# A change to a kernel

A Trainium2 kernel in Tile. Each change is traced through the code before it is run; then its result is given, and at the end why.

## The inputs

From the reference program:

~~~python
kernel_name = 'mk_decoder_preln_d1_seqx_r4_2af991'
~~~

The reference program's inputs, by name, type and shape:

~~~text
x: float32 [4, 512, 512]
ctx_2048: float32 [4, 64, 512]
L0_attn_Wq: float32 [2048, 512]
L0_attn_Wk: float32 [2048, 512]
L0_attn_Wv: float32 [2048, 512]
L0_attn_Wa: float32 [16, 512]
L0_attn_Wb: float32 [16, 512]
L0_attn_Wg: float32 [2048, 512]
L0_attn_Wo: float32 [512, 2048]
L0_attn_cw_q: float32 [2048, 4]
L0_attn_cb_q: float32 [2048]
L0_attn_cw_k: float32 [2048, 4]
L0_attn_cb_k: float32 [2048]
L0_attn_cw_v: float32 [2048, 4]
L0_attn_cb_v: float32 [2048]
L0_attn_A_log: float32 [16]
L0_attn_dt_bias: float32 [16]
L0_attn_norm_w: float32 [2048]
L0_xattn_Wq: float32 [512, 512]
L0_xattn_bq: float32 [512]
L0_xattn_Wkv: float32 [512, 1024]
L0_xattn_bkv: float32 [1024]
L0_xattn_Wp: float32 [512, 512]
L0_xattn_bp: float32 [512]
L0_ffn_ln1_w: float32 [512]
L0_ffn_ln2_w: float32 [512]
L0_ffn_wq: float32 [512, 2048]
L0_ffn_wk: float32 [512, 512]
L0_ffn_wv: float32 [512, 512]
L0_ffn_wo: float32 [2048, 512]
L0_ffn_qnorm_w: float32 [2048]
L0_ffn_knorm_w: float32 [512]
L0_ffn_router_w: float32 [512, 8]
L0_ffn_router_bias: float32 [8]
L0_ffn_wg: float32 [8, 512, 256]
L0_ffn_wu: float32 [8, 512, 256]
L0_ffn_wd: float32 [8, 256, 512]
~~~

## The kernel

This version passes the check below. Parts that the changes do not touch are left out, as marked.

~~~python
from contextlib import ExitStack
import numpy as np
import concourse.bass as bass
import concourse.tile as tile
from concourse import mybir
from concourse._compat import with_exitstack
F32 = mybir.dt.float32
AF = mybir.ActivationFunctionType
ALU = mybir.AluOpType
AX = mybir.AxisListType
PSUM = bass.MemoryType.PSUM
DRAM = bass.MemoryType.DRAM
P = 128
B, S, D = 4, 512, 512
NT = B * S // P
TB = S // P
KD = D // P
H1 = 16
HG = 2
NHG = H1 // HG
VD = H1 * P
M = 256
H2, HD2 = 16, 32
MAGIC = 1.5 * 2.0**23
H3, KV3, RD = 16, 4, 64
NE, NI = 8, 256
MASKED = -3.0e38
C_UP, C_LO, C_ONE, C_ID4, C_INV, N_TAB_A = 0, 1, 2, 3, 7, 15
C_ID, C_CAUSAL, C_ROPE, C_RANK, C_BEFORE, C_ONES, C_LIST, N_TAB = 0, 1, 2, 6, 7, 8, 9, 12
def _tables():
# ... lines 31 to 45 left out
    t[:, C_RANK, NE : 2 * NE] = np.arange(NE) * B * S
    t[:, C_RANK, 16 : 16 + NT] = c[:, :NT] * P + r
    t[:, C_RANK, 32:96] = np.arange(64)
    t[:, C_BEFORE] = r < c
# ... lines 50 to 55 left out
def row(ap, shape):
    return ap.partition_broadcast(shape[0])
@with_exitstack
def decoder(ctx: ExitStack, tc: tile.TileContext, a: dict, out: bass.AP):
# ... lines 60 to 62 left out
    const = ctx.enter_context(tc.tile_pool(name="const", bufs=1))
    tab = const.tile([P, C_LIST, P], F32, name="tab")
    nc.sync.dma_start(tab, a["tables"][:, 0:C_LIST, :])
    ident = tab[:, C_ID, :]
    mhalf = const.tile([P, 64], F32, name="mhalf")
    nc.vector.memset(mhalf, -0.5)
    def over(ap, n):
        return ap.unsqueeze(1).to_broadcast([P, n, ap.shape[1]])
    def along(ap, n):
        return ap.unsqueeze(2).to_broadcast([P, ap.shape[1], n])
    def rsqrt(dst, src, pool, add=0.0, mul=1.0):
        n = src.shape[1]
        t = pool.tile([P, 64], F32, name="rsq")
        nc.vector.tensor_scalar(t[:, :n], src, mul, add, ALU.mult, ALU.add)
        nc.gpsimd.tensor_tensor(dst, t[:, :n], mhalf[:, :n], ALU.pow)
    def layernorm(dst, src, pool):
        n = src.shape[1]
        mv = pool.tile([P, 4, 2], F32, name="ln_mv")
        for i in range(n):
            st = pool.tile([P, 6], F32, name="ln_st")
            nc.vector.bn_stats(st, src[:, i, :])
            nc.vector.bn_aggr(mv[:, i, :], st)
        rs = pool.tile([P, 4], F32, name="ln_rs")
        rsqrt(rs[:, :n], mv[:, :n, 1], pool, add=1e-5)
        for i in range(n):
            nc.vector.tensor_scalar(dst[:, i, :], src[:, i, :], mv[:, i, 0:1], rs[:, i : i + 1], ALU.subtract, ALU.mult)
    def chain(*gs):
        for g in gs:
            yield from g
    def run(*gs):
        for g in gs:
            for _ in g:
                pass
    def turns(*gs):
        gs = [(g, n) for g, n in gs if g is not None]
        while gs:
            left = []
            for g, n in gs:
                if all(next(g, gs) is not gs for _ in range(n)):
                    left.append((g, n))
            gs = left
            yield
    dram = ctx.enter_context(tc.tile_pool(name="dram", bufs=1, space=DRAM))
    x1d = dram.tile([NT, P, D], F32, name="x1d")
    with ExitStack() as st:
        keep = st.enter_context(tc.tile_pool(name="a_keep", bufs=1))
        wp = st.enter_context(tc.tile_pool(name="a_w", bufs=1))
        seq = st.enter_context(tc.tile_pool(name="a_seq", bufs=2))
        live = st.enter_context(tc.tile_pool(name="a_live", bufs=6))
        w2 = st.enter_context(tc.tile_pool(name="a_2", bufs=2))
        small = st.enter_context(tc.tile_pool(name="a_small", bufs=4))
        p_b = st.enter_context(tc.tile_pool(name="a_pb", bufs=4, space=PSUM))
        p_s = st.enter_context(tc.tile_pool(name="a_ps", bufs=2, space=PSUM))
        p_o = st.enter_context(tc.tile_pool(name="a_po", bufs=1, space=PSUM))
        tab_a = keep.tile([P, C_INV, P], F32, name="tab_a")
# ... lines 118 to 120 left out
        pp = keep.tile([P, 256], F32, name="pp")
# ... lines 122 to 125 left out
        wab = keep.tile([P, KD, 32], F32, name="wab")
        nc.sync.dma_start(wab, a["a_wab"])
        dtb = keep.tile([P, H1], F32, name="dtb")
        nc.sync.dma_start(dtb, row(a["a_dt"], [P, H1]))
        alog = keep.tile([P, H1], F32, name="alog")
        nc.sync.dma_start(alog, row(a["a_alog"], [P, H1]))
        nc.scalar.activation(alog, alog, AF.Exp)
        CH = 129 * P
        BLK = 32 * P + 32
        SLOTS = 3
        at_d = [dram.tile([HG * TB, CH], F32, name=f"at_d{n}") for n in range(SLOTS)]
        inv_d = [[dram.tile([HG * TB, CH], F32, name=f"{k}_d{n}") for k in "tx"] for n in range(2)]
        g_d = dram.tile([B, 2, H1 * TB, P], F32, name="g_d")
        r_d = [dram.tile([HG * TB, P], F32, name=f"r_d{n}") for n in range(SLOTS)]
        with tc.tile_pool(name="a_zero", bufs=1) as zp:
            zero = zp.tile([P, CH // P], F32, name="zero")
# ... lines 142 to 145 left out
        elim = [keep.tile([2 * HG * TB * 4] + s, F32, name=n) for n, s in (("iA", [32, 32]), ("iT", [32, 32]), ("iW", [256]))]
        Yd = [keep.tile([P, TB, 64], F32, name=f"Y{n}") for n in range(2)]
        for y in Yd:
            nc.gpsimd.memset(y, 0.0)
        def squares(d):
            return d[:, : P * P].rearrange("c (r t) -> r c t", r=P)
        def blocks(d):
            f = d.rearrange("c x -> (c x)").rearrange("(n x) -> n x", x=BLK)
            return f[:, : 32 * P].rearrange("n (r t) -> n r t", r=32)[:, :, 0:32]
        def chunks(t):
            return t.rearrange("p c j -> p (c j)")
        def scale(dst, src, by, p):
            for c in range(TB):
                nc.scalar.activation(dst[:, c, :], src[:, c, :], AF.Identity, scale=by[:, p * TB + c : p * TB + c + 1])
        seqs = {}
        def prologue(b):
            x = []
            for c in range(TB):
                t = w2.tile([P, D], F32, name="x_in")
# ... lines 165 to 169 left out
                if c == 0:
                    xnT = seq.tile([P, KD, S], F32, name="xnT")
                tp = p_b.tile([P, KD, P], F32, name="pb")
# ... lines 173 to 176 left out
            pab = p_b.tile([P, TB, 32], F32, name="pb")
# ... lines 178 to 180 left out
            g_a, lg, beta, gam, ngam, gend, gall = (seq.tile([P, H1, TB], F32, name=n) for n in ("g_a", "lg", "beta", "gam", "ngam", "gend", "gall"))
            nc.scalar.activation(beta, pab[:, :, 16:32].rearrange("p i h -> p h i"), AF.Sigmoid)
            nc.vector.tensor_tensor(g_a, pab[:, :, 0:16].rearrange("p i h -> p h i"), along(dtb, TB), ALU.add)
            y, z, w = (small.tile([P, H1, TB], F32, name=n, bufs=1) for n in ("sp_y", "sp_z", "sp_w"))
            nc.vector.scalar_tensor_tensor(y, g_a, -1.0, g_a, ALU.mult, ALU.min)
            nc.scalar.activation(y, y, AF.Exp)
            yield
# ... lines 188 to 197 left out
            nc.vector.tensor_scalar(y, y, 2.0, None, ALU.mult)
            nc.vector.scalar_tensor_tensor(y, g_a, 0.0, y, ALU.max, ALU.add)
            nc.vector.scalar_tensor_tensor(y, y, -1.0, along(alog, TB), ALU.mult, ALU.mult)
            nc.vector.tensor_scalar(lg, y, -200.0, None, ALU.max)
            yield
            lgf = lg.rearrange("p h i -> p (h i)")
            pg = p_b.tile([P, 3, H1 * TB], F32, name="pb")
            for n, m in enumerate((C_UP, C_LO, C_ONE)):
                nc.tensor.matmul(pg[:, n, :], tab_a[:, m, :], lgf, start=True, stop=True)
            for n, dst in enumerate((gam, gend, gall)):
                nc.scalar.activation(dst.rearrange("p h i -> p (h i)"), pg[:, n, :], AF.Exp)
            nc.vector.tensor_scalar(ngam, gam, -1.0, None, ALU.mult)
# ... lines 210 to 219 left out
            n2 = small.tile([P, H1, TB], mybir.dt.int32, name="n2", bufs=1)
# ... lines 221 to 224 left out
            tp = p_b.tile([H1 * TB, 2, P], F32, name="pb")
            nc.tensor.transpose(tp[:, 0, :], w.rearrange("p h i -> p (h i)"), ident)
            nc.tensor.transpose(tp[:, 1, :], gam.rearrange("p h i -> p (h i)"), ident)
            gr = small.tile([H1 * TB, 2, P], F32, name="gr", bufs=1)
# ... lines 229 to 236 left out
        def load_weights(m, *what):
            for n in what:
                if m < B * NHG:
                    t = wp.tile([P, KD, HG * P], F32, name=f"w{n}")
                    nc.sync.dma_start(t, a["a_w"][m % NHG][:, n])
                    weights[m, n] = t
        def conv(b, hg, p, m, wt, dst):
            h = hg * HG + p
            xnT = seqs[b][0]
            pj = p_b.tile([P, S], F32, name="pb")
# ... lines 247 to 254 left out
            ac = w2.tile([P, S], F32, name="cv", bufs=5)
# ... lines 256 to 264 left out
        def stage1(m):
# ... lines 266 to 269 left out
            def rows(n):
                ts = []
                for p in range(HG):
                    t = w2.tile([P, S], F32, name=f"row{n}")
                    nc.sync.dma_start(t, g_d[b, n, (hg * HG + p) * TB : (hg * HG + p + 1) * TB].rearrange("c t -> (c t)").partition_broadcast(P))
                    ts.append(t)
                return ts
            gb = rows(0)
            kT, kt = [], []
            ss = small.tile([P, HG * TB], F32, name="ss", bufs=2)
            for p in range(HG):
                t = live.tile([P, S], F32, name="kT")
# ... lines 282 to 285 left out
            for p in range(HG):
                tp = p_b.tile([P, TB, P], F32, name="pb")
                for c in range(TB):
                    nc.tensor.transpose(tp[:, c, :], kT[p][:, c * P : (c + 1) * P], ident)
                t = w2.tile([P, TB, P], F32, name="ktok")
                nc.scalar.copy(t, tp)
                kt.append(t)
                for c in range(TB):
                    junk = small.tile([P, P], F32, name="junk", bufs=2)
                    nc.scalar.activation(junk, tp[:, c, :], AF.Square, accum_out=ss[:, p * TB + c : p * TB + c + 1])
                yield
            rk, ee, ke = (small.tile([P, HG * TB], F32, name=n, bufs=2) for n in ("rk", "ee", "ke"))
            nr = small.tile([P, HG * TB], F32, name="nr", bufs=4)
# ... lines 299 to 306 left out
            for p in range(HG):
                e = w2.tile([P, TB, P], F32, name="em")
# ... lines 309 to 311 left out
            for p in range(HG):
                scale(em[p], em[p], ee, p)
                pk = p_b.tile([P, TB, P], F32, name="pb")
# ... lines 315 to 317 left out
                at = w2.tile([P, TB, P], F32, name="at")
# ... lines 319 to 324 left out
            for p in range(HG):
                q = w2.tile([P, S], F32, name="qh", bufs=2)
                yield from conv(b, hg, p, 0, wq, q)
                g = live.tile([P, S], F32, name="qg", bufs=4)
                nc.gpsimd.tensor_tensor(g, q, mb[p], ALU.mult)
                qg.append(g)
                t = w2.tile([P, S], F32, name="cv", bufs=5)
# ... lines 332 to 334 left out
                pq = p_b.tile([P, TB, P], F32, name="pb")
# ... lines 336 to 338 left out
                t = live.tile([P, TB, P], F32, name="pt", bufs=4)
# ... lines 340 to 343 left out
            pss = p_b.tile([P, HG * TB], F32, name="pb")
# ... lines 345 to 347 left out
            rq = small.tile([P, HG * TB], F32, name="rq", bufs=3)
# ... lines 349 to 352 left out
            for p in range(HG):
                t = live.tile([P, TB, P], F32, name="kdec", bufs=4)
# ... lines 355 to 360 left out
        def load_blocks(m):
            nb = HG * TB * 4
            A, T, W = (t[m % 2 * nb : (m % 2 + 1) * nb] for t in elim)
            nc.sync.dma_start(A, blocks(at_d[m % SLOTS]))
            inverses[m] = (A, T, W)
        def stage2_inverse(m):
            nb = HG * TB * 4
            A, T, W = inverses.pop(m)
            eng = nc.vector if m % 2 == 0 else nc.gpsimd
            ats = []
            for p in range(HG):
                cs = slice(p * TB, (p + 1) * TB)
                ao = w2.tile([P, TB, 2, 32], F32, name="ao", bufs=2)
                ah = w2.tile([P, TB, 64], F32, name="ah", bufs=2)
# ... lines 375 to 391 left out
            for p in range(HG):
                cs = slice(p * TB, (p + 1) * TB)
                t = w2.tile([P, TB, P], F32, name="T", bufs=2)
                x = w2.tile([P, TB, P], F32, name="X", bufs=4)
# ... lines 396 to 401 left out
        def stage2_values(m):
# ... lines 403 to 405 left out
            tp = p_b.tile([HG * TB, P], F32, name="pb")
            nc.tensor.transpose(tp, rq, ident)
            rr = small.tile([HG * TB, P], F32, name="rr", bufs=2)
# ... lines 409 to 411 left out
            for p in range(HG):
                t = yield from conv(b, hg, p, 2, wv, None)
                yield
                tp = p_b.tile([P, TB, P], F32, name="pb")
                for c in range(TB):
                    nc.tensor.transpose(tp[:, c, :], t[:, c * P : (c + 1) * P], ident)
                v = w2.tile([P, TB, P], F32, name="vn", bufs=4)
# ... lines 419 to 422 left out
            for p in range(HG):
                g = w2.tile([P, S], F32, name="gs", bufs=3)
# ... lines 425 to 428 left out
        def odd(t):
            return t.rearrange("p (b o j) -> p b o j", o=2, j=32)[:, :, 1, :]
        def even(t):
            return t.rearrange("p (b o j) -> p b o j", o=2, j=32)[:, :, 0, :]
        outs = {}
        def stage3(m):
# ... lines 435 to 439 left out
            for p in range(HG):
                py = p_b.tile([P, TB, 64], F32, name="pb")
# ... lines 442 to 446 left out
            for p in range(HG):
                pt_ = p_b.tile([P, TB, 32], F32, name="pb")
                for c in range(TB):
                    nc.tensor.matmul(pt_[0:32, c, :], Xs[p][:, c, 32:64], Yd[p][:, c, 0:32], start=True, stop=True)
                px = p_b.tile([P, TB, 64], F32, name="pb")
# ... lines 452 to 458 left out
            for p in range(HG):
                py = p_b.tile([P, TB, 64], F32, name="pb")
                for c in range(TB):
                    nc.tensor.matmul(py[64:128, c, :], ats[p][1][0:64, c, :], Ts[p][0:64, c, 0:64], start=True, stop=True)
                y = w2.tile([P, TB, 64], F32, name="Y6")
# ... lines 464 to 466 left out
            for p in range(HG):
                px = p_b.tile([P, TB, 64], F32, name="pb")
# ... lines 469 to 473 left out
            for p in range(HG):
                t = w2.tile([P, S], F32, name="rrow", bufs=2)
# ... lines 476 to 479 left out
            po = [p_o.tile([P, TB, P], F32, name=f"po{p}") for p in range(HG)]
            for c in range(TB):
                cs = slice(c * P, (c + 1) * P)
                rs = []
                for p in range(HG):
# ... lines 485 to 488 left out
                    pk = p_s.tile([P, P], F32, name="ps")
                    nc.tensor.matmul(pk, kT[p][:, cs], st_[p], start=True, stop=True)
                    r = small.tile([P, P], F32, name="r", bufs=3)
# ... lines 492 to 496 left out
                for p in range(HG):
                    pu = p_s.tile([P, P], F32, name="ps")
                    nc.tensor.matmul(pu, Xs[p][:, c, :], rs[p], start=True, stop=True)
                    u = small.tile([P, P], F32, name="u", bufs=4)
# ... lines 501 to 504 left out
                for p in range(HG):
                    h = hg * HG + p
                    if c < TB - 1:
                        pn = p_s.tile([P, P], F32, name="ps")
                        nc.tensor.matmul(pn, kd_[p][:, c, :], us[p], start=True, stop=True)
                        s_ = small.tile([P, P], F32, name="state", bufs=4)
# ... lines 511 to 522 left out
            if hg == 0:
                acc[b] = w2.tile([P, S], F32, name="acc", bufs=1)
            for p in range(HG):
                o_ = w2.tile([P, S], F32, name="og", bufs=2)
                nc.vector.scalar_tensor_tensor(o_, chunks(po[p]), nw[:, hg * HG + p : hg * HG + p + 1], gs[p], ALU.mult, ALU.mult)
                og.append(o_)
            for p in range(HG):
                sq = w2.tile([P, S], F32, name="cv", bufs=5)
# ... lines 531 to 538 left out
        def output(m):
            b, hg = divmod(m, NHG)
            og = outs.pop(m)
            wot = wp.tile([P, HG, D], F32, name="wot", bufs=2)
            nc.sync.dma_start(wot, a["a_wo"][hg])
            for c in range(TB):
                pw = p_b.tile([P, D], F32, name="pb")
                for p in range(HG):
                    nc.tensor.matmul(pw, og[p][:, c * P : (c + 1) * P], wot[:, p, :], start=p == 0, stop=p == HG - 1)
                if hg == 0:
                    xa[c] = w2.tile([P, D], F32, name="xa", bufs=4)
# ... lines 550 to 553 left out
            if hg == NHG - 1:
                pq = p_b.tile([P, TB], F32, name="pb")
                for c in range(TB):
                    nc.tensor.matmul(pq[:, c : c + 1], acc[b][:, c * P : (c + 1) * P], ones1, start=True, stop=True)
                rs = small.tile([P, TB], F32, name="a_rs")
                rsqrt(rs, pq, small, add=1e-6, mul=1.0 / VD)
                yield
                for c in range(TB):
                    xr = w2.tile([P, D], F32, name="x_in")
# ... lines 563 to 566 left out
        NP = B * NHG
# ... lines 568 to 570 left out
        for m in range(NP):
# ... lines 572 to 586 left out
            run(rest)
        run(output(NP - 1))
    x2d = dram.tile([NT, P, D], F32, name="x2d")
    x3d = dram.tile([NT, P, D], F32, name="x3d")
    CAP = B * S
    LISTS = NE * CAP + NE * P
    lists = dram.tile([LISTS, 2], F32, name="lists")
    nc.sync.dma_start(lists.rearrange("(p n) c -> p (n c)", p=P), a["tables"][:, C_LIST:N_TAB, :].rearrange("p a b -> p (a b)")[:, 0 : LISTS // P * 2])
    hd = dram.tile([CAP + P, D], F32, name="hd")
    acc = dram.tile([CAP + P, D], F32, name="acc")
    with ExitStack() as st:
        keep = st.enter_context(tc.tile_pool(name="b_keep", bufs=1))
        small = st.enter_context(tc.tile_pool(name="b_small", bufs=4))
        p_b = st.enter_context(tc.tile_pool(name="b_pb", bufs=3, space=PSUM))
        p_s = st.enter_context(tc.tile_pool(name="b_ps", bufs=2, space=PSUM))
        p_1 = st.enter_context(tc.tile_pool(name="b_p1", bufs=1, space=PSUM))
        wa = st.enter_context(tc.tile_pool(name="b_a", bufs=2))
        mid = st.enter_context(ExitStack())
        wq_ = mid.enter_context(tc.tile_pool(name="b_q", bufs=2))
        top = mid.enter_context(ExitStack())
        zero = wa.tile([P, 4, P], F32, name="eT", bufs=3).rearrange("p a b -> p (a b)")
# ... lines 608 to 610 left out
        x_keep = top.enter_context(tc.tile_pool(name="x_keep", bufs=1))
        wq = x_keep.tile([P, KD, D], F32, name="wq")
        nc.sync.dma_start(wq, a["b_wq"].rearrange("(k p) c -> p k c", p=P))
        wpj = x_keep.tile([P, KD, D], F32, name="wpj")
        nc.sync.dma_start(wpj, a["b_wp"].rearrange("(k p) c -> p k c", p=P))
        def rows(pool, n, src, w):
            t = pool.tile([P, w], F32, name=n)
            nc.sync.dma_start(t, row(a[src], [P, w]))
            return t
# ... lines 620 to 622 left out
        rw = keep.tile([P, KD, NE], F32, name="rw")
        nc.sync.dma_start(rw, a["d_rw"].rearrange("(k p) e -> p k e", p=P))
        prep = ExitStack()
        w1 = prep.enter_context(tc.tile_pool(name="b_1", bufs=1))
        w2 = prep.enter_context(tc.tile_pool(name="b_prep", bufs=1))
        wkv = w1.tile([P, KD, 2 * D], F32, name="wkv")
        nc.sync.dma_start(wkv, a["b_wkv"].rearrange("(k p) c -> p k c", p=P))
        bk = w1.tile([P, D], F32, name="bk")
        nc.sync.dma_start(bk, row(a["b_bk"], [P, D]))
        bv = w1.tile([P, KD], F32, name="bv")
        nc.sync.dma_start(bv, a["b_bv"])
        def transposed(src, pool, name, bufs=2):
            tp = p_b.tile([P, KD, P], F32, name="pb")
            for kd in range(KD):
                nc.tensor.transpose(tp[:, kd, :], src[:, kd * P : (kd + 1) * P], ident)
            t = pool.tile([P, KD, P], F32, name=name, bufs=bufs)
            nc.scalar.copy(t, tp)
            return t
        def quantised(dst, src, n, width):
            s = small.tile([P, H2], F32, name="fq_s")
            r = small.tile([P, H2], F32, name="fq_r")
            v = src.rearrange("p (n w) -> p n w", n=n)
            o = dst.rearrange("p (n w) -> p n w", n=n)
            nc.vector.tensor_reduce(s[:, :n], v, AX.X, ALU.max, apply_absolute_value=True)
            nc.vector.tensor_scalar(s[:, :n], s[:, :n], 1.0 / 127.0, 1e-8, ALU.mult, ALU.max)
            nc.vector.reciprocal(r[:, :n], s[:, :n])
            nc.vector.tensor_tensor(o, v, along(r[:, :n], width), ALU.mult)
            nc.vector.tensor_scalar(dst, dst, MAGIC, MAGIC, ALU.add, ALU.subtract)
            nc.vector.tensor_scalar(dst, dst, 127.0, -127.0, ALU.min, ALU.max)
            nc.gpsimd.tensor_tensor(o, o, along(s[:, :n], width), ALU.mult)
        ctxT = w1.tile([P, KD, M], F32, name="ctxT")
        for kt in range(2):
            c = w2.tile([P, D], F32, name="xn")
# ... lines 656 to 658 left out
        x_kT = x_keep.tile([P, KD, M], F32, name="x_kT")
        x_val = x_keep.tile([P, 2, D], F32, name="x_val")
        for kt in range(2):
            pk = p_b.tile([P, D], F32, name="pb")
            for kd in range(KD):
                nc.tensor.matmul(pk, ctxT[:, kd, kt * P : (kt + 1) * P], wkv[:, kd, 0:D], start=kd == 0, stop=kd == KD - 1)
            k = w2.tile([P, D], F32, name="xn")
            nc.vector.tensor_tensor(k, pk, bk, ALU.add)
            kq = w2.tile([P, D], F32, name="qq")
            quantised(kq, k, H2, HD2)
            t = transposed(kq, w2, "xT", bufs=1)
            nc.vector.tensor_copy(x_kT[:, :, kt * P : (kt + 1) * P], t)
        for c in range(KD):
            pv = p_b.tile([P, D], F32, name="pb")
            for kd in range(KD):
                nc.tensor.matmul(pv[:, :M], wkv[:, kd, D + c * P : D + (c + 1) * P], ctxT[:, kd, :], start=kd == 0, stop=kd == KD - 1)
            v = w2.tile([P, D], F32, name="xn")
            nc.vector.tensor_scalar(v[:, :M], pv[:, :M], bv[:, c : c + 1], None, ALU.add)
            vq = w2.tile([P, D], F32, name="qq")
            quantised(vq[:, :M], v[:, :M], 1, M)
            tp = p_b.tile([P, KD, P], F32, name="pb")
            for kt in range(2):
# ... lines 681 to 683 left out
        w2 = top.enter_context(tc.tile_pool(name="b_x", bufs=2))
        SC2 = 1.0 / P
        def rms(src, n, w2):
            ss = small.tile([P, 1], F32, name="rms_s")
            junk = w2.tile([P, D], F32, name="junk", bufs=1)
            nc.scalar.activation(junk, src, AF.Square, accum_out=ss)
            r = small.tile([P, 1], F32, name="rms_r")
            rsqrt(r, ss, small, add=1e-6, mul=1.0 / n)
            return r
        def rope(t, n, c):
            u = t.rearrange("p (h d) -> p h d", h=n)
            ang = tab[:, C_ROPE + c, :]
            t1 = wq_.tile([P, 4, RD], F32, name="rope_c")
            t2 = wq_.tile([P, 4, RD], F32, name="rope_s")
            hd = RD // 2
            nc.gpsimd.tensor_tensor(t2[:, :n, 0:hd], u[:, :, hd:RD], over(ang[:, RD : RD + hd], n), ALU.mult)
            nc.gpsimd.tensor_tensor(t2[:, :n, hd:RD], u[:, :, 0:hd], over(ang[:, RD + hd : 2 * RD], n), ALU.mult)
            nc.vector.tensor_tensor(t1[:, :n, :], u[:, :, 0:RD], over(ang[:, 0:RD], n), ALU.mult)
            nc.vector.tensor_tensor(u[:, :, 0:RD], t1[:, :n, :], t2[:, :n, :], ALU.add)
        def idle(n):
            for _ in range(n):
                yield
        hTs = {}
        def cross(i):
            xi = w2.tile([P, D], F32, name="xi")
            nc.sync.dma_start(xi, x1d[i])
            yield
            xn = w2.tile([P, D], F32, name="xn", bufs=1)
            layernorm(xn.unsqueeze(1), xi.unsqueeze(1), small)
            yield
            xT = transposed(xn, w2, "xT")
            yield
            pq = p_b.tile([P, D], F32, name="pb")
            for kd in range(KD):
                nc.tensor.matmul(pq, xT[:, kd, :], wq[:, kd, :], start=kd == 0, stop=kd == KD - 1)
            q = w2.tile([P, D], F32, name="xq", bufs=1)
            nc.vector.tensor_tensor(q, pq, bq, ALU.add)
            yield
            nc.scalar.mul(q, q, float(1.0 / np.sqrt(np.float32(HD2))))
            qq = w2.tile([P, D], F32, name="qq", bufs=1)
            quantised(qq, q, H2, HD2)
            yield
            yield
            qT = transposed(qq, w2, "x_qT", bufs=1)
            yield
            ssum = small.tile([P, H2], F32, name="ssum", bufs=2)
            pa = p_1.tile([P, D], F32, name="pa")
            def weighted(e, hs):
                tp = p_b.tile([P, 4, P], F32, name="pb")
                for n in range(2):
                    for kt in range(2):
                        nc.tensor.transpose(tp[:, 2 * n + kt, :], e[:, n, kt * P : (kt + 1) * P], ident)
                eT = w2.tile([P, 4, P], F32, name="x_eT")
                nc.vector.tensor_scalar(eT, tp, MAGIC, None, ALU.subtract)
                yield
                for n, h in enumerate(hs):
                    for kt in range(2):
                        nc.tensor.matmul(pa[:, h * HD2 : (h + 1) * HD2], eT[:, 2 * n + kt, :], x_val[:, kt, h * HD2 : (h + 1) * HD2], start=kt == 0, stop=kt == 1)
            before = None
            for n in range(0, H2, 2):
                hs = (n // 8 * 8 + n // 2 % 4, n // 8 * 8 + n // 2 % 4 + 4)
                ps = p_1.tile([P, 2, M], F32, name="x_ps")
                for m, h in enumerate(hs):
                    r = slice(h % 4 * HD2, (h % 4 + 1) * HD2)
                    nc.tensor.matmul(ps[:, m, :], qT[r, h // 4, :], x_kT[r, h // 4, :], start=True, stop=True)
                nm = small.tile([P, 2], F32, name="nm")
                nc.vector.tensor_reduce(nm, ps, AX.X, ALU.max, negate=True)
                e = w2.tile([P, 2, M], F32, name="x_e")
                for m, h in enumerate(hs):
                    nc.scalar.activation(e[:, m, :], ps[:, m, :], AF.Exp, bias=nm[:, m : m + 1], accum_out=ssum[:, h : h + 1])
                ef = e.rearrange("p n m -> p (n m)")
# ... lines 755 to 763 left out
            at = w2.tile([P, D], F32, name="xn", bufs=1)
            nc.vector.tensor_tensor(at.rearrange("p (h d) -> p h d", h=H2), pa.rearrange("p (h d) -> p h d", h=H2), along(ssum, HD2), ALU.mult)
            yield
            aT = transposed(at, w2, "xT")
            yield
            pw = p_b.tile([P, D], F32, name="pb")
            for kd in range(KD):
                nc.tensor.matmul(pw, aT[:, kd, :], wpj[:, kd, :], start=kd == 0, stop=kd == KD - 1)
            x2 = w2.tile([P, D], F32, name="x2", bufs=1)
            nc.vector.tensor_tensor(x2, pw, bp, ALU.add)
            nc.gpsimd.tensor_tensor(x2, x2, xi, ALU.add)
            nc.sync.dma_start(x2d[i], x2)
            yield
            x3 = w2.tile([P, D], F32, name="x3", bufs=1)
            layernorm(x3.unsqueeze(1), x2.unsqueeze(1), small)
            nc.sync.dma_start(x3d[i], x3)
            yield
            r = rms(x3, D, w2)
            h = w2.tile([P, D], F32, name="xn", bufs=1)
            nc.vector.scalar_tensor_tensor(h, x3, r, ln1, ALU.mult, ALU.mult)
            yield
            hTs[i] = transposed(h, wq_, "hT", bufs=2)
            yield
        kv, qs = {}, {}
        chunk_q = [(a["c_wk"], 0), (a["c_wv"], 0)] + [(a["c_wq"], g * D) for g in range(4)]
        ahead_q, ahead_o = [], []
        NQ, NO = 2 * len(chunk_q), H3 // 2
        def load_q():
            n = pieces[0] % NQ
            w, c0 = chunk_q[n // 2]
            if pieces[0] < NQ * NT:
                t = wq_.tile([P, KD // 2, D], F32, name="c_q", bufs=4)
                nc.sync.dma_start(t, w[n % 2 * (D // 2) : (n % 2 + 1) * (D // 2), c0 : c0 + D].rearrange("(k p) c -> p k c", p=P))
                ahead_q.append(t)
            pieces[0] += 1
        def load_o():
            n = pieces[1] % NO
            if pieces[1] < NO * NT:
                t = wa.tile([P, 2, D], F32, name="c_o", bufs=3)
                nc.sync.dma_start(t, a["c_wo"][n * 2 * P : (n + 1) * 2 * P].rearrange("(k p) c -> p k c", p=P))
                ahead_o.append(t)
            pieces[1] += 1
        pieces = [0, 0]
        for _ in range(4):
            load_q()
        for _ in range(3):
            load_o()
        def qkv(i):
            c = i % TB
            hT = hTs.pop(i)
            def project():
                pj = p_b.tile([P, D], F32, name="pb")
                for kd in range(KD):
                    if kd % 2 == 0:
                        w = ahead_q.pop(0)
                    nc.tensor.matmul(pj, hT[:, kd, :], w[:, kd % 2, :], start=kd == 0, stop=kd == KD - 1)
                    if kd % 2:
                        load_q()
                return pj
            def channels(t, dst):
                tp = p_b.tile([P, 4, P], F32, name="pb")
                for n in range(4):
                    nc.tensor.transpose(tp[:, n, :], t[:, n * P : (n + 1) * P], ident)
                nc.scalar.copy(dst, tp)
            kT, val = (wa.tile([P, KV3, P], F32, name=n, bufs=TB + 1) for n in ("kT", "val"))
            kv[i] = (kT, val)
            pk = project()
            rk = rms(pk, KV3 * P, wq_)
            kk = wq_.tile([P, KV3 * P], F32, name="kk", bufs=1)
            nc.vector.scalar_tensor_tensor(kk, pk, rk, kw, ALU.mult, ALU.mult)
            yield
            rope(kk, KV3, c)
            pv = project()
            nc.scalar.copy(val.rearrange("p g d -> p (g d)"), pv)
            yield
            channels(kk, kT)
            sq = small.tile([P, 4], F32, name="sq")
            before = None
            qT = []
            for g in range(4):
                pq = project()
                junk = wq_.tile([P, D], F32, name="junk", bufs=1)
                nc.scalar.activation(junk, pq, AF.Square, accum_out=sq[:, g : g + 1])
                q = wq_.tile([P, D], F32, name="q")
                nc.vector.tensor_tensor(q, pq, qw[:, g * D : (g + 1) * D], ALU.mult)
                rope(q, 4, c)
                yield
                if before is not None:
                    qT.append(wa.tile([P, 4, P], F32, name="qT", bufs=6))
                    channels(before, qT[-1])
                    yield
                before = q
            rq = small.tile([P, 1], F32, name="rq")
            nc.vector.tensor_reduce(rq, sq, AX.X, ALU.add)
            rsqrt(rq, rq, small, add=1e-6 / SC2, mul=1.0 / (H3 * P) / SC2)
            yield
            qT.append(wa.tile([P, 4, P], F32, name="qT", bufs=6))
            channels(before, qT[-1])
            qs[i] = (qT, rq)
        def attention(i):
            c = i % TB
            tiles = [kv[k] for k in range(i - c, i + 1)]
            nk = (c + 1) * P
            qT, rq = qs.pop(i)
            oT = wa.tile([P, H3, P], F32, name="oT", bufs=1)
            both = 2 if c < 2 else 1
            def scores(g, out):
                e = [wa.tile([P, S], F32, name="e", bufs=8) for _ in range(4)]
                es = small.tile([P, 4], F32, name="es")
                nm = small.tile([P, 4], F32, name="nm")
                for n in range(0, 4, both):
                    ps = p_s.tile([P, both, S // both], F32, name="ps")
                    for m in range(both):
                        for k, (kT, _) in enumerate(tiles):
                            nc.tensor.matmul(ps[:, m, k * P : (k + 1) * P], qT[g][:, n + m, :], kT[:, g, :], start=True, stop=True)
                    diag = ps[:, :, nk - P : nk]
                    nc.vector.tensor_tensor(diag, diag, over(tab[:, C_CAUSAL, :], both), ALU.add)
                    nc.vector.tensor_reduce(nm[:, n : n + both], ps[:, :, :nk], AX.X, ALU.max, negate=True)
                    nc.vector.tensor_scalar(nm[:, n : n + both], nm[:, n : n + both], rq, None, ALU.mult)
                    for m in range(both):
                        nc.scalar.activation(e[n + m][:, :nk], ps[:, m, :nk], AF.Exp, bias=nm[:, n + m : n + m + 1], scale=rq, accum_out=es[:, n + m : n + m + 1])
                    yield
                nc.vector.reciprocal(es, es)
                for n in range(4):
                    nc.vector.tensor_scalar(e[n][:, :nk], e[n][:, :nk], es[:, n : n + 1], None, ALU.mult)
                out.append(e)
                yield
            def values(g, e):
                po = p_1.tile([P, 4, P], F32, name="po")
                for k, (_, val) in enumerate(tiles):
                    tp = p_b.tile([P, 4, P], F32, name="pb")
                    for n in range(4):
                        nc.tensor.transpose(tp[:, n, :], e[n][:, k * P : (k + 1) * P], ident)
                    eT = wa.tile([P, 4, P], F32, name="eT", bufs=3)
                    nc.scalar.copy(eT, tp)
                    yield
                    nc.tensor.matmul(po, val[:, g, :], eT, start=k == 0, stop=k == c)
                nc.vector.tensor_copy(oT[:, 4 * g : 4 * g + 4, :], po)
                yield
            es = []
            yield from scores(0, es)
            for g in range(4):
                if g < 3:
                    yield from scores(g + 1, es)
                yield from values(g, es.pop(0))
            x3 = wa.tile([P, D], F32, name="x3_in")
            nc.sync.dma_start(x3, x3d[i])
            pw = p_1.tile([P, D], F32, name="po")
            for h in range(0, H3, 2):
                w = ahead_o.pop(0)
                for m in range(2):
                    nc.tensor.matmul(pw, oT[:, h + m, :], w[:, m, :], start=h + m == 0, stop=h + m == H3 - 1)
                load_o()
                if h % 4:
                    yield
            nc.vector.tensor_tensor(x3, pw, x3, ALU.add)
            xs[i] = x3
        xs = {}
        lgt = keep.tile([P, NT, NE], F32, name="lgt")
        count = keep.tile([P, NE], F32, name="count")
        nc.vector.memset(count, 0.0)
        token = tab[:, C_RANK, 16 : 16 + NT]
        rank_row, first_row = tab[:, C_RANK, 0:NE], tab[:, C_RANK, NE : 2 * NE]
        def rest_of(i):
            x1 = xs.pop(i)
            x2 = wa.tile([P, D], F32, name="x2_in", bufs=1)
            nc.sync.dma_start(x2, x2d[i])
            ss = small.tile([P, 1], F32, name="rms_s")
            h = wa.tile([P, D], F32, name="h2", bufs=1)
            nc.scalar.activation(h, x1, AF.Square, accum_out=ss)
            r = small.tile([P, 1], F32, name="rms_r")
            rsqrt(r, ss, small, add=1e-6, mul=1.0 / D)
            nc.vector.scalar_tensor_tensor(h, x1, r, ln2, ALU.mult, ALU.mult)
            nc.sync.dma_start(hd[i * P : (i + 1) * P], h)
            nc.gpsimd.tensor_tensor(x2, x2, x1, ALU.add)
            nc.sync.dma_start(acc[i * P : (i + 1) * P], x2)
            yield
            hT = transposed(h, wa, "eT", bufs=3)
            yield
            pl = p_b.tile([P, NE], F32, name="pb")
            for kd in range(KD):
                nc.tensor.matmul(pl, hT[:, kd, :], rw[:, kd, :], start=kd == 0, stop=kd == KD - 1)
            nc.vector.tensor_copy(lgt[:, i, :], pl)
            yield
        def route(i0, n):
            shape = [P, n, NE]
            flat = lambda t: t.rearrange("p n e -> p (n e)")
            sig, key, w = (small.tile(shape, F32, name=k, bufs=1) for k in ("r_sig", "r_key", "r_w"))
            hot = [small.tile(shape, F32, name=f"r_hot{k}", bufs=1) for k in range(2)]
            m = small.tile([P, n], F32, name="r_m", bufs=1)
            nc.scalar.activation(sig, lgt[:, i0 : i0 + n, :], AF.Sigmoid)
            nc.vector.tensor_tensor(key, sig, over(rb, n), ALU.add)
            for k in range(2):
                nc.vector.tensor_reduce(m, key, AX.X, ALU.max)
                nc.vector.tensor_tensor(hot[k], key, along(m, NE), ALU.is_equal)
                nc.vector.tensor_tensor(hot[k], hot[k], over(rank_row, n), ALU.mult)
                nc.vector.tensor_reduce(m, hot[k], AX.X, ALU.max)
                nc.vector.tensor_tensor(hot[k], hot[k], along(m, NE), ALU.is_equal)
                if k == 0:
                    nc.vector.scalar_tensor_tensor(key, hot[0], MASKED, key, ALU.mult, ALU.add)
            nc.vector.tensor_tensor(key, hot[0], hot[1], ALU.add)
            yield
            pl = p_b.tile([P, n + 1, NE], F32, name="pb")
            for t in range(n):
                nc.tensor.matmul(pl[:, t, :], tab[:, C_BEFORE, :], key[:, t, :], start=True, stop=t == 0)
                for u in range(t):
                    nc.tensor.matmul(pl[:, t, :], tab[:, C_ONES, :], key[:, u, :], start=False, stop=u == t - 1)
            for t in range(n):
                nc.tensor.matmul(pl[:, n, :], tab[:, C_ONES, :], key[:, t, :], start=t == 0, stop=t == n - 1)
            nc.vector.tensor_tensor(w, key, sig, ALU.mult)
            nc.vector.tensor_reduce(m, w, AX.X, ALU.add)
            nc.vector.reciprocal(m, m)
            nc.vector.tensor_tensor(w, w, along(m, NE), ALU.mult)
            base = small.tile([P, NE], F32, name="r_base", bufs=1)
            nc.vector.tensor_tensor(base, count, first_row, ALU.add)
            yield
            nc.vector.tensor_tensor(sig, pl[:, 0:n, :], over(base, n), ALU.add)
            nc.vector.tensor_tensor(count, count, pl[:, n, :], ALU.add)
            place = small.tile([P, n, 2], mybir.dt.int32, name="r_place", bufs=1)
            entry = small.tile([P, n, 2, 2], F32, name="r_entry", bufs=1)
            for k in range(2):
                nc.vector.tensor_tensor(key, hot[k], sig, ALU.mult)
                nc.vector.tensor_reduce(m, key, AX.X, ALU.add)
                nc.vector.tensor_copy(place[:, :, k], m)
                nc.vector.tensor_copy(entry[:, :, k, 0], token[:, i0 : i0 + n])
                nc.vector.tensor_tensor(key, hot[k], w, ALU.mult)
                nc.vector.tensor_reduce(entry[:, :, k, 1], key, AX.X, ALU.add)
            for t in range(n):
                for k in range(2):
                    nc.gpsimd.indirect_dma_start(
                        lists[:, :],
                        bass.IndirectOffsetOnAxis(place[:, t, k : k + 1].bitcast(mybir.dt.uint32), 0),
                        entry[:, t, k, :],
                        None,
                        bounds_check=LISTS - 1,
                    )
                yield
        run(cross(0))
        run(turns((cross(1), 2), (qkv(0), 1)))
        for i in range(NT):
            rest = []
            if i > 0:
                rest.append((rest_of(i - 1), 1))
            if i in (4, 8, 12):
                rest.append((chain(idle(3), route(i - 4, 4)), 1))
            if i == NT - 1:
                rest.append((chain(idle(3), route(12, 3)), 1))
            if i + 1 < NT:
                rest.append((qkv(i + 1), 1))
            if i + 2 < NT:
                rest.append((cross(i + 2), 2))
            rest = turns(*rest)
            for _ in attention(i):
                next(rest, None)
            run(rest)
            if i == NT - 3:
                top.close()
            if i == NT - 2:
                mid.close()
                we = st.enter_context(tc.tile_pool(name="d_w", bufs=1))
                w_gu = we.tile([P, NE, KD, 2, NI], F32, name="w_gu")
                w_d = we.tile([P, NE, NI // P, D], F32, name="w_d")
                for e in range(NE):
                    nc.sync.dma_start(w_gu[:, e, :, 0, :], a["d_wg"][e].rearrange("(k p) c -> p k c", p=P))
                    nc.sync.dma_start(w_gu[:, e, :, 1, :], a["d_wu"][e].rearrange("(k p) c -> p k c", p=P))
                    nc.sync.dma_start(w_d[:, e, :, :], a["d_wd"][e].rearrange("(k p) c -> p k c", p=P))
        run(rest_of(NT - 1), route(NT - 1, 1))
        NBLK = 2 * CAP // P + NE - 1
        nb, end = small.tile([P, NE], F32, name="nb"), small.tile([P, NE], F32, name="end")
# ... lines 1033 to 1036 left out
        past = small.tile([P, NBLK, NE], F32, name="past", bufs=1)
        blk = tab[:, C_RANK, 32 : 32 + NBLK]
        nc.vector.tensor_tensor(past, along(blk, NE), over(end, NBLK), ALU.is_ge)
        be, bs = small.tile([P, NBLK], F32, name="be", bufs=1), small.tile([P, NBLK], F32, name="bs", bufs=1)
# ... lines 1041 to 1046 left out
        mine = small.tile([P, 1], F32, name="mine", bufs=1)
        nc.vector.tensor_reduce(mine, bs, AX.X, ALU.add)
        at = small.tile([P, 1], mybir.dt.int32, name="at", bufs=1)
        nc.vector.tensor_copy(at, mine)
        both_ = wa.tile([P, 4, P], F32, name="qT", bufs=6).rearrange("p a b -> p (a b)")[:, 0 : 2 * P]
# ... lines 1052 to 1057 left out
        )
        nc.vector.tensor_scalar(be, be, float(NE - 1), None, ALU.min)
        who = small.tile([P, NBLK], mybir.dt.int32, name="who", bufs=1)
        nc.vector.tensor_copy(who, be)
        pe = p_b.tile([P, 2, NBLK], F32, name="pb")
        for k in range(2):
            nc.tensor.transpose(pe[:, k, :], both_[0:NBLK].rearrange("p (s c) -> p c s", c=2)[:, k, :], ident[0:NBLK, 0:NBLK])
        who_ = small.tile([P, NBLK], mybir.dt.int32, name="tok", bufs=1)
        nc.vector.tensor_copy(who_, pe[:, 0, :])
        weight = small.tile([P, NBLK], F32, name="weight", bufs=1)
        nc.vector.tensor_copy(weight, pe[:, 1, :])
        rows_of, experts = {}, {}
        def where(b):
            return bass.IndirectOffsetOnAxis(who_[:, b : b + 1].bitcast(mybir.dt.uint32), 0)
        def fetch_rows(b):
            t = wa.tile([P, 4, P], F32, name="qT", bufs=6)
            nc.gpsimd.indirect_dma_start(t.rearrange("p a b -> p (a b)"), None, hd[:, :], where(b), bounds_check=CAP + P - 1)
            rows_of[b] = t
        def expert_of(b):
            if b % 13 == 0:
                _, vs = nc.values_load_multi_w_load_instructions(
                    who[0:1, b : b + 13],
                    engines=[mybir.EngineType.PE],
                    min_val=0,
                    max_val=NE - 1,
                    skip_runtime_bounds_check_because="a count of at most 8, clamped to 7 above",
                )
                for n, v in enumerate(vs):
                    experts[b + n] = v
            return experts[b]
        hTs, acts = {}, {}
        def turned(b):
            t = rows_of.pop(b)
            tp = p_b.tile([P, KD, P], F32, name="pb")
            for kd in range(KD):
                nc.tensor.transpose(tp[:, kd, :], t[:, kd, :], ident)
            hTs[b] = wa.tile([P, KD, P], F32, name="eT", bufs=3)
            nc.vector.tensor_copy(hTs[b], tp)
        def gate_up(b):
            hT = hTs.pop(b)
            e = expert_of(b)
            pg = p_s.tile([P, 2, NI], F32, name="ps")
            for kd in range(KD):
                nc.tensor.matmul(pg, hT[:, kd, :], w_gu[:, bass.ds(e, 1), kd, :, :], start=kd == 0, stop=kd == KD - 1)
            sg = wa.tile([P, 4, P], F32, name="kT", bufs=TB + 1).rearrange("p a b -> p (a b)")[:, 0:NI]
            nc.scalar.activation(sg, pg[:, 0, :], AF.Silu)
            nc.vector.tensor_tensor(sg, sg, pg[:, 1, :], ALU.mult)
            acts[b] = sg
        def down(b):
            sg = acts.pop(b)
            tp = p_b.tile([P, NI // P, P], F32, name="pb")
            for k in range(NI // P):
                nc.tensor.transpose(tp[:, k, :], sg[:, k * P : (k + 1) * P], ident)
            aT = wa.tile([P, S], F32, name="e", bufs=8)
            nc.scalar.copy(aT[:, 0:NI], tp.rearrange("p a b -> p (a b)"))
            yield
            py = p_1.tile([P, D], F32, name="po")
            for k in range(NI // P):
                nc.tensor.matmul(py, aT[:, k * P : (k + 1) * P], w_d[:, bass.ds(experts[b], 1), k, :], start=k == 0, stop=k == NI // P - 1)
            y = wa.tile([P, 4, P], F32, name="val", bufs=TB + 1).rearrange("p a b -> p (a b)")
# ... lines 1118 to 1125 left out
        for b in range(NBLK):
            d = down(b)
            if b + 1 < NBLK:
                gate_up(b + 1)
            next(d)
            if b + 2 < NBLK:
                turned(b + 2)
            run(d)
            if b + 4 < NBLK:
                fetch_rows(b + 4)
        nc.sync.dma_start(out, acc[0:CAP])
_OUT = (B, S, D)
def _layouts(i):
    def A(v):
        return np.ascontiguousarray(np.asarray(v))
# ... lines 1141 to 1163 left out
def _program(arrays):
    import concourse.bacc as bacc
    nc = bacc.Bacc("TRN2", target_bir_lowering=False, num_devices=1)
    aps = {
        n: nc.dram_tensor(f"in_{n}_dram", v.shape, mybir.dt.from_np(v.dtype), kind="ExternalInput").ap()
        for n, v in arrays.items()
    }
    o = nc.dram_tensor("out_0_dram", (B * S, D), F32, kind="ExternalOutput").ap()
    with tile.TileContext(nc) as tc:
        decoder(tc, aps, o)
    return nc
def kernel(**inputs):
    from concourse.bass_utils import run_bass_kernel_spmd as run
    arrays = _layouts(inputs)
    nc = _program(arrays)
    r = run(nc, [{f"in_{n}_dram": v for n, v in arrays.items()}], core_ids=[0])
    return r.results[0]["out_0_dram"].reshape(_OUT)
~~~

## The check

Each version is built for the chip and then run in the instruction-level simulator with its race detector on. The run must end, and the outputs must be finite and agree with the reference within bounds. A version can fail by a data race, a semaphore race, a deadlock, NaN or inf, wrong values, a read of memory that it has not written, or a refusal by the build. The simulator fills memory that was never written with NaN and refuses most reads of bytes that still belong to an earlier tile. Tile gives a tile its slot at its first write; tiles of one tag take their slots in the order in which the code first writes them, while other ready work may be reordered; a deadlock over slots is found when the kernel is built.

## Change 1, to the kernel above

~~~diff
--- before.py
+++ after.py
@@ -89,6 +89,21 @@
     def chain(*gs):
         for g in gs:
             yield from g
+    steps = {}
+    def weave(*gs):
+        todo = []
+        for n, (g, kind) in enumerate(gs):
+            todo.append([0.0, 1.0 / steps.get(kind, 30), n, g, kind, 0])
+        while todo:
+            t = min(todo)
+            try:
+                next(t[3])
+                t[5] += 1
+                t[0] += t[1]
+            except StopIteration:
+                steps[t[4]] = max(t[5], 1)
+                todo.remove(t)
+            yield
     def run(*gs):
         for g in gs:
             for _ in g:
@@ -703,7 +718,7 @@
         def idle(n):
             for _ in range(n):
                 yield
-        hTs = {}
+        hTs, x2s = {}, {}
         def cross(i):
             xi = w2.tile([P, D], F32, name="xi")
             nc.sync.dma_start(xi, x1d[i])
@@ -720,11 +735,10 @@
             nc.vector.tensor_tensor(q, pq, bq, ALU.add)
             yield
             nc.scalar.mul(q, q, float(1.0 / np.sqrt(np.float32(HD2))))
-            qq = w2.tile([P, D], F32, name="qq", bufs=1)
-            quantised(qq, q, H2, HD2)
-            yield
-            yield
-            qT = transposed(qq, w2, "x_qT", bufs=1)
+            quantised(q, q, H2, HD2)
+            yield
+            yield
+            qT = transposed(q, w2, "x_qT", bufs=1)
             yield
             ssum = small.tile([P, H2], F32, name="ssum", bufs=2)
             pa = p_1.tile([P, D], F32, name="pa")
@@ -773,14 +787,18 @@
             nc.vector.tensor_tensor(x2, pw, bp, ALU.add)
             nc.gpsimd.tensor_tensor(x2, x2, xi, ALU.add)
             nc.sync.dma_start(x2d[i], x2)
-            yield
+            x2s[i] = x2
+        def norms(i):
+            x2 = x2s.pop(i)
             x3 = w2.tile([P, D], F32, name="x3", bufs=1)
             layernorm(x3.unsqueeze(1), x2.unsqueeze(1), small)
             nc.sync.dma_start(x3d[i], x3)
             yield
             r = rms(x3, D, w2)
-            h = w2.tile([P, D], F32, name="xn", bufs=1)
+            yield
+            h = w2.tile([P, D], F32, name="h3", bufs=1)
             nc.vector.scalar_tensor_tensor(h, x3, r, ln1, ALU.mult, ALU.mult)
+            yield
             yield
             hTs[i] = transposed(h, wq_, "hT", bufs=2)
             yield
@@ -999,26 +1017,22 @@
                     )
                 yield
         run(cross(0))
-        run(turns((cross(1), 2), (qkv(0), 1)))
+        run(weave((chain(norms(0), qkv(0)), "first"), (cross(1), "cross")))
         for i in range(NT):
-            rest = []
+            streams = [(attention(i), f"attention{i % TB}")]
             if i > 0:
-                rest.append((rest_of(i - 1), 1))
+                streams.append((rest_of(i - 1), "rest_of"))
             if i in (4, 8, 12):
-                rest.append((chain(idle(3), route(i - 4, 4)), 1))
+                streams.append((chain(idle(3), route(i - 4, 4)), "route"))
             if i == NT - 1:
-                rest.append((chain(idle(3), route(12, 3)), 1))
+                streams.append((chain(idle(3), route(12, 3)), "route"))
             if i + 1 < NT:
-                rest.append((qkv(i + 1), 1))
+                streams.append((chain(norms(i + 1), qkv(i + 1)), "qkv"))
             if i + 2 < NT:
-                rest.append((cross(i + 2), 2))
-            rest = turns(*rest)
-            for _ in attention(i):
-                next(rest, None)
-            run(rest)
-            if i == NT - 3:
+                streams.append((cross(i + 2), "cross"))
+            run(weave(*streams))
+            if i == NT - 2:
                 top.close()
-            if i == NT - 2:
                 mid.close()
                 we = st.enter_context(tc.tile_pool(name="d_w", bufs=1))
                 w_gu = we.tile([P, NE, KD, 2, NI], F32, name="w_gu")
~~~

### Trace

1. The diff, in order.
   - `weave` and `steps`: a new interleaver. Each generator carries a progress number and advances by 1/(remembered count), default 30; the smallest progress runs next.
   - `hTs, x2s = {}, {}`: a new dictionary that carries the `x2` tile.
   - `cross`: tag `qq` is dropped and `quantised(q, q, H2, HD2)` works in place on `xq`.
   - `cross` now ends at `x2s[i] = x2`. `norms(i)` takes over layernorm, `x3`, `rms`, `hT`, with new tag `h3` (bufs=1) in place of the third `xn`.
   - Driver: `turns` gives way to `weave`; `norms` is chained before `qkv`; `top.close()` moves from i = NT-3 to i = NT-2.

2. `weave` in Python. Are the entries comparable? They are `[progress, increment, n, g, kind, count]`, and `n` differs in every entry, so `min` never compares generators. `todo.remove(t)` matches only `t`, for the same reason. On StopIteration `steps[kind]` stores the number of successful `next` calls. Sound as code.

3. In-place `quantised(q, q, ...)`. `tensor_reduce` reads `q` into `s` first. Then `tensor_tensor(o, v, along(r...))` writes the same elements it reads, with the same access pattern, and `v` is not read again. The Trainium skill warns of partial overlap in the two-port modes; this overlap is exact, and `tensor_tensor` has no two-port mode. The result is unchanged, and `transposed(q, ...)` reads it under the same name.

4. Tag `x2`, bufs=1. In iteration i, `norms(i+1)` reads `x2s[i+1]` and `cross(i+2)` writes the next `x2`. The layernorm is in the first step of `norms`, at progress 0.0, while `cross` reaches `x2` only in its last step. The readers of the old tile (layernorm, and `nc.sync.dma_start(x2d[i], x2)` from the earlier weave) need nothing from the new `x2`. No slot cycle. For the first trip, `run(cross(0))` fills `x2s[0]` before `norms(0)` pops it.

5. Tags `x3`, `h3`, `hT`, `xn`. Only one `norms` runs per weave, so `x3` and `h3` at bufs=1 are reused after their readers have been traced. `xn` now serves only `xn` and `at`, in sequence. `hTs[i]` is filled before `qkv(i)` starts, because `chain` runs the generator body lazily. Space in `b_x` is one 2 KiB `qq` out, one 2 KiB `h3` in.

6. `top.close()`. The last `norms` is `norms(15)`, run at i = 14 = NT-2 and using `w2` of `top`. The close at i = 14 follows `run(weave(*streams))`, then `mid.close()`, then `d_w`. The order suits the nesting.

7. PSUM `pb` (bufs=3) and `qT` (bufs=6) under the new interleaving. The third and fourth `qT` of `qkv(i+1)` wait for `scores(0)` and `scores(1)` of `attention(i)`. Those use `ps` and `e`, not later `pb` tiles, so the wait ends. `pl` in `route` holds one `pb` across a yield, leaving two. No cycle is seen.

8. Data passed between concurrent streams: which pairs lie within one weave? `x3d[i]`, `kv[i]`, `qs[i]` and `xs[i-1]` are all produced in an earlier weave that ran to the end. The remaining pair is `lgt`: `rest_of(i - 1)` writes it and `route(i - 4, 4)` reads it, both in iteration i = 4, 8, 12. Formerly `idle(3)` kept them in order: with one step each per round, the third step of `rest_of` came in round 3, and the first real step of `route` in round 4.

9. The same by hand under `weave`, at i = 4. `rest_of` has three yields: after the `acc` store, after `transposed`, and after `nc.vector.tensor_copy(lgt[:, i, :], pl)`. Iterations 1 to 3 leave `steps["rest_of"] = 3`, increment 1/3. Its steps run at progress 0, 1/3 and 2/3; the `lgt[:, 3, :]` write is in the one at 2/3. The kind `"route"` has not run before, so its increment is 1/30. Its idle steps run at 0, 1/30 and 2/30, and the first real step at 3/30 = 0.1.

10. So at progress 0.1 the code emits `nc.scalar.activation(sig, lgt[:, i0 : i0 + n, :], AF.Sigmoid)` with i0 = 0, n = 4, reading `lgt[:, 0:4, :]`. At that point `lgt[:, 0..2, :]` have been written in iterations 1 to 3. `lgt[:, 3, :]` is written only when `rest_of(3)` comes up at 2/3. Can another stream's pace delay `route`? No: `min` always takes the least progress, and 0.1 is below 2/3 whatever the others do.

11. Does Tile repair the order? Dependencies follow the order in which instructions are traced, so a read traced before its write is a write-after-read: the write is held behind the read. The 8 columns `lgt[:, 3, :]` are therefore read before any write. Does anything initialise `lgt`? `lgt = keep.tile([P, NT, NE], F32, name="lgt")` has no memset; only `count` has one. The bytes are fresh NaN, or what a tile of the closed first stage left there.

12. Other trips. After i = 4, `route` with n = 4 has 3 + 2 + 4 = 9 yields, so at i = 8 its real start is at 3/9, still before 2/3. At i = 12 it is the same. At i = 15 `route(12, 3)` reads `lgt[:, 14, :]` early too. The fault repeats, and `idle(3)` no longer guarantees anything.

13. Weighing. Buffers, in-place arithmetic and pool closing hold. The certain fault, on every schedule, is the sigmoid at i = 4 reading a slice of `lgt` before its write. It involves no race, since the order is enforced, only the wrong way round. The forecast is a read of unwritten or stale bytes; NaN reported further on, from those same bytes, is the less likely label.

Verdict before the run: it reads memory that it has not written, or goes out of bounds (chance of passing: 3 in 100).

### Result

The version read memory that it had not written, or went out of bounds.

~~~text
RuntimeError: Attempt to read data for sbuf tensor lgt_17702 (id: 3065) accessed memory that's potentially conflicting with
  - tab_a_92 (line 132, id: 8)
~~~

## Trying a fix

Steps 9 to 11 found this fault. The message names `lgt_17702`, id 3065, as the tensor read; line 132 and id 8 belong to the first stage's `tab_a_92`, whose stale bytes lie there. Chaining `rest_of` before `route` supplies the missing order, also at `NT - 1`, whatever the step counts.

~~~diff
--- before.py
+++ after.py
@@ -1021,10 +1021,10 @@
         for i in range(NT):
             streams = [(attention(i), f"attention{i % TB}")]
-            if i > 0:
+            if i > 0 and i not in (4, 8, 12, NT - 1):
                 streams.append((rest_of(i - 1), "rest_of"))
             if i in (4, 8, 12):
-                streams.append((chain(idle(3), route(i - 4, 4)), "route"))
+                streams.append((chain(rest_of(i - 1), route(i - 4, 4)), "route"))
             if i == NT - 1:
-                streams.append((chain(idle(3), route(12, 3)), "route"))
+                streams.append((chain(rest_of(i - 1), route(12, 3)), "route"))
             if i + 1 < NT:
                 streams.append((chain(norms(i + 1), qkv(i + 1)), "qkv"))
~~~

`chain` exhausts `rest_of(i - 1)` before `route` starts, so each slice of `lgt` is written before the sigmoid is traced. The three yields of `rest_of` replace those of `idle(3)`, so the count for n = 4 stays 9. No tile or byte is added. The remaining risk is another fault after i = 4 that the stopped run hid, or a slot cycle from the shifted interleaving of `pb` and `eT`; neither is visible in the printed lines. Chance of passing: 88 in 100.

The patched version passed the check.

The run confirms that tracing `rest_of(i - 1)` before `route` removes the stale read of `lgt`; nothing hidden behind it failed. It does not test the four trips separately, and the patched version was not run on a chip. The patch cures the fault. On those trips `rest_of` loses its own pace and runs at that of the kind `"route"`. No sound interleaving of the two is lost, since the first real step of `route` reads the slice that the last real step of `rest_of` writes. `idle` now has no use in the printed lines.

## Why change 1 failed

The rule comes from the code: `lgt` has no memset, so each slice must be written before it is read. In the passing kernel `turns` gave each of these two streams one step a round, so three idle rounds put the read in round 4, after the write in round 3. A chip would be harmed too (not run): it would route the tokens of tile 3 by leftover bytes.

The trace in hindsight. The forecast was right, by the right cause. Steps 9 and 10 decided it, and they hold. Recounted: `route` with n = 4 has 2 + 4 yields, so 9 with `idle(3)`, as step 12 has it. Step 11 left open fresh NaN or leftovers; the message settles leftovers. It does not name the slice or the instruction, so i = 4 is very likely rather than shown. The pass of the patched version, which keeps in-place `quantised`, `norms` and the later `top.close()`, fits steps 3 to 6 in the simulator. Step 7's slot argument rested partly on left-out lines of `cross`; the patched version interleaves `rest_of` and `route` differently, so its pass supports that argument only in part.

To carry over. When a change replaces a round-robin interleaver by one paced by step counts, find every pair of streams ordered only by how their steps alternate, idle steps among them, and compute when the write and the read now come. If the read can come first, make the order explicit, for instance by chaining the two.
